# A change to a kernel

A Trainium2 kernel in raw Bass. Each change is traced through the code before it is run; then its result is given, and at the end why.

## The inputs

The reference program's inputs, by name, type and shape:

~~~text
x: float32 [64, 256, 256]
ctx_1024: float32 [64, 77, 256]
mask_BxSxS2_ik0: int32 [64, 256, 77]
g_xattn: float32 [1]
g_ffn: float32 [1]
L0_xattn_W: float32 [256, 256]
L0_xattn_b: float32 [256]
L0_ffn_weight: float32 [256, 256]
~~~

## The kernel

This version passes the check below.

~~~python
from contextlib import ExitStack
import concourse.bass as bass
from concourse import mybir
F32 = mybir.dt.float32
F32R = mybir.dt.float32r
I32 = mybir.dt.int32
ALU = mybir.AluOpType
ACT = mybir.ActivationFunctionType
AX = mybir.AxisListType
P = 128
R = 4
EPS = 1e-5
NEG = -1e9
DMA = 16
def flamingo_block(nc: bass.Bass, x: bass.AP, ctx: bass.AP, mask: bass.AP, g_xattn: bass.AP,
                   g_ffn: bass.AP, w_q: bass.AP, b_q: bass.AP, w_ffn: bass.AP, out: bass.AP):
    NB, S, D = x.shape
    K = ctx.shape[1]
    T = S // P
    C = D // P
    assert T == 2 and C == 2 and K <= P and NB % R == 0 and R * K <= 512 and T * D <= 512
    x_rows = x.rearrange("b (p j) d -> b p j d", j=T)
    out_rows = out.rearrange("b (p j) d -> b p j d", j=T)
    mask_rows = mask.rearrange("b (p j) k -> b p j k", j=T)
    ctx_keys = ctx.rearrange("b k d -> k b d")
    with ExitStack() as stack:
        def sb(name, shape, dt=F32):
            return stack.enter_context(nc.sbuf_tensor(name, shape, dt))
        def ps(name, shape):
            return stack.enter_context(nc.psum_tensor(name, shape, F32))
        def sem(name):
            return stack.enter_context(nc.semaphore(name))
        ident = sb("ident", [P, P])
        wq_raw = sb("wq_raw", [P, C, D])
        wq_c = sb("wq_c", [P, C, D])
        wf_raw = sb("wf_raw", [P, C, D])
        wf_pos = sb("wf_pos", [P, C, D])
        wf_sign = sb("wf_sign", [P, C, D])
        wf_c = sb("wf_c", [P, C, D])
        wf_t = sb("wf_t", [P, C, D], F32R)
        row_sum = sb("row_sum", [P, 2 * C])
        row_mean = sb("row_mean", [P, 2 * C])
        bq_col = sb("bq_col", [P, C])
        g_raw = sb("g_raw", [P, 2])
        g_tanh = sb("g_tanh", [P, 2])
        gate_attn = sb("gate_attn", [P, T])
        gate_ffn = sb("gate_ffn", [P, T])
        minus_half = sb("minus_half", [P, T])
        eps = sb("eps", [P, T])
        x_in = sb("x_in", [P, R, T, D])
        mask_in = sb("mask_in", [P, R, T, K], I32)
        ctx_v = sb("ctx_v", [K, R, D])
        ctx_q = sb("ctx_q", [K, R, D])
        ctx_t = sb("ctx_t", [P, C, R, K])
        m_sb = sb("m_sb", [P, C, R, K])
        nb_ctx = sb("nb_ctx", [K, R])
        xs = sb("xs", [P, 2, T, D])
        x_t = sb("x_t", [P, 2, C, S])
        l_t = sb("l_t", [K, 2, S])
        neg_mask = sb("neg_mask", [P, 2, T, K])
        neg_l = sb("neg_l", [P, 2, T, K])
        neg_max = sb("neg_max", [P, R, T])
        prob = sb("prob", [P, 2, T, K])
        prob_sum = sb("prob_sum", [P, R, T])
        recip = sb("recip", [P, R, T])
        c1 = sb("c1", [P, R, T])
        p_t = sb("p_t", [K, 2, S])
        x1 = sb("x1", [P, R, T, D])
        x1_hi = sb("x1_hi", [P, 2, C, S], F32R)
        x1_lo = sb("x1_lo", [P, 2, C, S], F32R)
        st1 = sb("st1", [P, 2, T, 6])
        mv1 = sb("mv1", [P, R, T, 2])
        ve1 = sb("ve1", [P, R, T])
        rstd1 = sb("rstd1", [P, R, T])
        st2 = sb("st2", [P, 2, T, 6])
        mv2 = sb("mv2", [P, R, T, 2])
        ve2 = sb("ve2", [P, R, T])
        rstd2 = sb("rstd2", [P, R, T])
        c2 = sb("c2", [P, R, T])
        y = sb("y", [P, R, T, D])
        xt_ps = ps("xt_ps", [P, C, S])
        ctx_ps = ps("ctx_ps", [P, 512])
        lt_ps = ps("lt_ps", [P, 512])
        row_ps = ps("row_ps", [P, 512])
        pt_ps = ps("pt_ps", [P, 512])
        pv_ps = ps("pv_ps", [P, T, D])
        x1t_ps = ps("x1t_ps", [P, C, S])
        ffn_ps = ps("ffn_ps", [P, T, D])
        const_loaded = sem("const_loaded")
        ident_ready = sem("ident_ready")
        half_ready = sem("half_ready")
        gate_ready = sem("gate_ready")
        tanh_ready = sem("tanh_ready")
        prep_step = sem("prep_step")
        wq_ready = sem("wq_ready")
        wf_ready = sem("wf_ready")
        wft_psum = sem("wft_psum")
        wft_ready = sem("wft_ready")
        x_loaded = [sem(f"x_loaded{r}") for r in range(R)]
        mask_loaded = [sem(f"mask_loaded{r}") for r in range(R)]
        ctxv_loaded = [sem(f"ctxv_loaded{r}") for r in range(R)]
        ctxq_loaded = sem("ctxq_loaded")
        y_stored = [sem(f"y_stored{r}") for r in range(R)]
        stats1_part = sem("stats1_part")
        stats1_done = sem("stats1_done")
        ve1_done = sem("ve1_done")
        rstd1_done = sem("rstd1_done")
        xs_done = sem("xs_done")
        negmask_done = sem("negmask_done")
        xt_psum = sem("xt_psum")
        xt_done = sem("xt_done")
        lt_psum = sem("lt_psum")
        lt_done = sem("lt_done")
        row_psum = sem("row_psum")
        logits_done = sem("logits_done")
        exp_done = sem("exp_done")
        pt_psum = sem("pt_psum")
        pt_done = sem("pt_done")
        recip_done = sem("recip_done")
        c1_done = sem("c1_done")
        pv_psum = sem("pv_psum")
        x1_done = sem("x1_done")
        stats2_part = sem("stats2_part")
        stats2_done = sem("stats2_done")
        ve2_done = sem("ve2_done")
        rstd2_done = sem("rstd2_done")
        c2_done = sem("c2_done")
        x1t_psum = sem("x1t_psum")
        hi_done = sem("hi_done")
        lo_done = sem("lo_done")
        ffn_psum = sem("ffn_psum")
        y_done = sem("y_done")
        ctx_psum = sem("ctx_psum")
        ctx_done = sem("ctx_done")
        def at_least(eng, s, value):
            if not isinstance(value, int) or value > 0:
                eng.wait_ge(s, value)
        def landed(t0, n):
            return t0 * (DMA // R) + DMA * (n // R + 1)
        def exists(t0, n):
            return not isinstance(t0, int) or 0 <= t0 + n < NB
        FIRST = R
        LAST = NB - R
        END = NB + 3
        def pipeline(eng, slot):
            for t in range(FIRST):
                slot(t - t % R, t % R)
            with eng.Fori(FIRST // R, LAST // R) as group:
                for r in range(R):
                    slot(group * R, r)
            for t in range(LAST, END):
                slot(t - t % R, t % R)
        block = stack.enter_context(nc.Block())
        @block.sync
        def _(sp):
            def load(t0, n):
                i = n % R
                sp.dma_start(x_in[:, i], x_rows[t0 + n]).then_inc(x_loaded[i], DMA)
                sp.dma_start(mask_in[:, i], mask_rows[t0 + n]).then_inc(mask_loaded[i], DMA)
                sp.dma_start(ctx_v[:, i], ctx_keys[:, t0 + n]).then_inc(ctxv_loaded[i], DMA)
            sp.dma_start(ctx_q[:], ctx_keys[:, 0:R]).then_inc(ctxq_loaded, DMA)
            sp.dma_start(wq_raw[:], w_q.rearrange("(c p) i -> p c i", c=C)).then_inc(const_loaded, DMA)
            sp.dma_start(x_in[:, 0], x_rows[0]).then_inc(x_loaded[0], DMA)
            sp.dma_start(bq_col[:], b_q.rearrange("(c p) -> p c", c=C),
                         allow_slow_non_contiguous=True).then_inc(const_loaded, DMA)
            sp.dma_start(g_raw[:, 0:1], g_xattn.partition_broadcast(P)).then_inc(const_loaded, DMA)
            sp.dma_start(g_raw[:, 1:2], g_ffn.partition_broadcast(P)).then_inc(const_loaded, DMA)
            sp.dma_start(wf_raw[:], w_ffn.rearrange("(c p) i -> p c i", c=C)).then_inc(const_loaded, DMA)
            sp.dma_start(mask_in[:, 0], mask_rows[0]).then_inc(mask_loaded[0], DMA)
            sp.dma_start(ctx_v[:, 0], ctx_keys[:, 0]).then_inc(ctxv_loaded[0], DMA)
            for n in range(1, R - 1):
                load(0, n)
            def slot(t0, r):
                t = t0 + r
                if r == 0 and exists(t0, R):
                    sp.wait_ge(ctx_psum, t + 2)
                    sp.dma_start(ctx_q[:], ctx_keys[:, bass.ds(t0 + R, R)]).then_inc(ctxq_loaded, DMA)
                if exists(t0, r - 3):
                    i = (r - 3) % R
                    at_least(sp, y_done, t - 2)
                    sp.dma_start(out_rows[t - 3], y[:, i]).then_inc(y_stored[i], DMA)
                if exists(t0, r + 3):
                    at_least(sp, x1_done, t)
                    at_least(sp, pv_psum, t)
                    at_least(sp, negmask_done, t)
                    load(t0, r + 3)
            pipeline(sp, slot)
            for i in range(R):
                sp.wait_ge(y_stored[i], DMA * (NB // R))
        @block.gpsimd
        def _(pool):
            pool.memset(ident[:], 0.0).then_inc(ident_ready, 1)
            pool.memset(minus_half[:], -0.5).then_inc(half_ready, 1)
            pool.memset(eps[:], EPS).then_inc(half_ready, 1)
            pool.wait_ge(ident_ready, 1)
            pool.affine_select(out=ident[:], in_=ident[:], compare_op=ALU.not_equal, fill=1.0, base=0,
                               pattern=[[-1, P]], channel_multiplier=1).then_inc(ident_ready, 1)
            pool.wait_ge(half_ready, 2)
            def add_eps(mv, ve, i, k, stats, ve_done):
                pool.wait_ge(stats, k)
                pool.tensor_tensor(ve[:, i], mv[:, i, :, 1], eps[:], ALU.add).then_inc(ve_done, 1)
            def power(ve, res, i, k, ve_done, res_done):
                pool.wait_ge(ve_done, k)
                pool.tensor_tensor(res[:, i], ve[:, i], minus_half[:], ALU.pow).then_inc(res_done, 1)
            def negmask(n):
                pool.tensor_scalar(neg_mask[:, n % 2], mask_in[:, n % R], -1.0, NEG, ALU.add,
                                   ALU.mult).then_inc(negmask_done, 1)
            add_eps(mv1, ve1, 0, 1, stats1_done, ve1_done)
            power(ve1, rstd1, 0, 1, ve1_done, rstd1_done)
            add_eps(mv1, ve1, 1, 2, stats1_done, ve1_done)
            power(ve1, rstd1, 1, 2, ve1_done, rstd1_done)
            pool.wait_ge(mask_loaded[0], DMA)
            negmask(0)
            pool.wait_ge(gate_ready, 2)
            def slot(t0, r):
                t = t0 + r
                if exists(t0, r + 1):
                    at_least(pool, logits_done, t)
                    pool.wait_ge(mask_loaded[(r + 1) % R], landed(t0, r + 1))
                if exists(t0, r + 1) and exists(t0, r - 1):
                    add_eps(mv1, ve1, (r + 1) % R, t + 2, stats1_done, ve1_done)
                if exists(t0, r + 1):
                    negmask(r + 1)
                if exists(t0, r + 1) and exists(t0, r - 1):
                    power(ve1, rstd1, (r + 1) % R, t + 2, ve1_done, rstd1_done)
                if exists(t0, r - 2):
                    i = (r - 2) % R
                    add_eps(mv2, ve2, i, t - 1, stats2_done, ve2_done)
                    power(ve2, rstd2, i, t - 1, ve2_done, rstd2_done)
                    pool.wait_ge(rstd2_done, t - 1)
                    pool.tensor_tensor(c2[:, i], rstd2[:, i], gate_ffn[:], ALU.mult).then_inc(c2_done, 1)
            pipeline(pool, slot)
        @block.scalar
        def _(act):
            def scale_rows(t0, n):
                i = n % R
                act.wait_ge(rstd1_done, t0 + n + 1)
                act.wait_ge(x_loaded[i], landed(t0, n))
                at_least(act, xt_psum, t0 + n - 1)
                for j in range(T):
                    ins = act.activation(xs[:, n % 2, j], x_in[:, i, j], ACT.Copy,
                                         scale=rstd1[:, i, j:j + 1])
                ins.then_inc(xs_done, 1)
            def keys_step(half, count):
                act.wait_ge(ctx_psum, count)
                act.activation(ctx_t[:, :, 2 * half:2 * half + 2, :],
                               ctx_ps[:, 0:C * 2 * K].rearrange("p (c b k) -> p c b k", c=C, b=2),
                               ACT.Copy).then_inc(ctx_done, 1)
            def m_step(c, count):
                act.wait_ge(ctx_psum, count)
                if c == 0:
                    act.activation(nb_ctx[:], ctx_ps[0:K, R * K:R * K + R], ACT.Copy, scale=-1.0)
                act.activation(m_sb[:, c], ctx_ps[:, 0:R * K].rearrange("p (b k) -> p b k", b=R),
                               ACT.Copy).then_inc(ctx_done, 1)
            act.wait_ge(const_loaded, 5 * DMA)
            act.activation(g_tanh[:], g_raw[:], ACT.Tanh).then_inc(tanh_ready, 1)
            keys_step(0, 1)
            keys_step(1, 2)
            m_step(0, 3)
            scale_rows(0, 0)
            act.wait_ge(wft_psum, 1)
            act.activation(wf_t[:], ffn_ps[:], ACT.Copy).then_inc(wft_ready, 1)
            def slot(t0, r):
                t = t0 + r
                if exists(t0, r):
                    act.wait_ge(xt_psum, t + 1)
                    at_least(act, lt_psum, t - 1)
                    act.activation(x_t[:, r % 2], xt_ps[:], ACT.Copy).then_inc(xt_done, 1)
                if r == 0 and exists(t0, r):
                    m_step(1, t + 4)
                if r in (1, 2) and exists(t0, R):
                    keys_step(r - 1, t + 4)
                if exists(t0, r - 1):
                    act.wait_ge(pt_psum, t)
                    at_least(act, pv_psum, t - 2)
                    act.activation(p_t[:, (r - 1) % 2], pt_ps[0:K, 0:S], ACT.Copy).then_inc(pt_done, 1)
                if exists(t0, r - 2):
                    act.wait_ge(x1t_psum, t - 1)
                    at_least(act, ffn_psum, t - 3)
                    act.activation(x1_hi[:, r % 2], x1t_ps[:], ACT.Copy).then_inc(hi_done, 1)
                if exists(t0, r):
                    act.wait_ge(lt_psum, t + 1)
                    at_least(act, row_psum, t - 1)
                    act.activation(l_t[:, r % 2], lt_ps[0:K, 0:S], ACT.Identity, scale=-1.0,
                                   bias=nb_ctx[:, r:r + 1]).then_inc(lt_done, 1)
                if exists(t0, r + 1):
                    scale_rows(t0, r + 1)
                if r == 3 and exists(t0, R):
                    m_step(0, t + 4)
                if exists(t0, r):
                    act.wait_ge(logits_done, t + 1)
                    at_least(act, pt_psum, t - 1)
                    for j in range(T):
                        ins = act.activation(prob[:, r % 2, j], neg_l[:, r % 2, j], ACT.Exp, scale=-1.0,
                                             bias=neg_max[:, r, j:j + 1],
                                             accum_out=prob_sum[:, r, j:j + 1])
                    ins.then_inc(exp_done, 1)
            pipeline(act, slot)
        @block.vector
        def _(dve):
            def moments(src, st, i, n, part):
                for j in range(T):
                    ins = dve.bn_stats(st[:, n % 2, j], src[:, i, j])
                ins.then_inc(part, 1)
            def combine(st, mv, i, n, done):
                for j in range(T):
                    ins = dve.bn_aggr(mv[:, i, j], st[:, n % 2, j])
                ins.then_inc(done, 1)
            def stats1(n):
                dve.wait_ge(x_loaded[n], DMA)
                moments(x_in, st1, n, n, stats1_part)
                dve.wait_ge(stats1_part, n + 1)
                combine(st1, mv1, n, n, stats1_done)
            step = [0]
            def prepared(ins):
                step[0] += 1
                ins.then_inc(prep_step, 1)
                return step[0]
            dve.wait_ge(const_loaded, 5 * DMA)
            dve.wait_ge(prep_step, prepared(dve.tensor_reduce(row_sum[:, 0:C], wq_raw[:], AX.X, ALU.add)))
            dve.wait_ge(prep_step, prepared(dve.tensor_scalar(row_mean[:, 0:C], row_sum[:, 0:C], 1.0 / D,
                                                              None, ALU.mult)))
            for c in range(C):
                ins = dve.tensor_scalar(wq_c[:, c], wq_raw[:, c], row_mean[:, c:c + 1], None, ALU.subtract)
            ins.then_inc(wq_ready, 1)
            stats1(0)
            stats1(1)
            dve.wait_ge(prep_step, prepared(dve.tensor_scalar(wf_pos[:], wf_raw[:], 0.0, None, ALU.is_gt)))
            dve.wait_ge(prep_step, prepared(dve.tensor_scalar(wf_sign[:], wf_raw[:], 0.0, None, ALU.is_lt)))
            dve.wait_ge(prep_step, prepared(dve.tensor_tensor(wf_sign[:], wf_pos[:], wf_sign[:],
                                                              ALU.subtract)))
            dve.wait_ge(prep_step, prepared(dve.tensor_reduce(row_sum[:, C:2 * C], wf_sign[:], AX.X, ALU.add)))
            dve.wait_ge(prep_step, prepared(dve.tensor_scalar(row_mean[:, C:2 * C], row_sum[:, C:2 * C],
                                                              1.0 / D, None, ALU.mult)))
            for c in range(C):
                ins = dve.tensor_scalar(wf_c[:, c], wf_sign[:, c], row_mean[:, C + c:C + c + 1], None,
                                        ALU.subtract)
            ins.then_inc(wf_ready, 1)
            dve.wait_ge(tanh_ready, 1)
            for j in range(T):
                dve.tensor_copy(gate_attn[:, j:j + 1], g_tanh[:, 0:1])
                ins = dve.tensor_copy(gate_ffn[:, j:j + 1], g_tanh[:, 1:2])
                ins.then_inc(gate_ready, 1)
            def slot(t0, r):
                t = t0 + r
                if exists(t0, r + 1) and exists(t0, r - 1):
                    dve.wait_ge(stats1_part, t + 2)
                if exists(t0, r - 3):
                    i = (r - 3) % R
                    dve.wait_ge(ffn_psum, t - 2)
                    dve.wait_ge(c2_done, t - 2)
                    if exists(t0, r - 7):
                        dve.wait_ge(y_stored[i], landed(t0, r - 7))
                    for j in range(T):
                        ins = dve.scalar_tensor_tensor(out=y[:, i, j], in0=ffn_ps[:, j],
                                                       scalar=c2[:, i, j:j + 1], in1=x1[:, i, j],
                                                       op0=ALU.mult, op1=ALU.add)
                    ins.then_inc(y_done, 1)
                if exists(t0, r + 1) and exists(t0, r - 1):
                    combine(st1, mv1, (r + 1) % R, r + 1, stats1_done)
                if exists(t0, r - 2):
                    dve.wait_ge(x1_done, t - 1)
                    moments(x1, st2, (r - 2) % R, r, stats2_part)
                if exists(t0, r - 1):
                    i = (r - 1) % R
                    dve.wait_ge(exp_done, t)
                    dve.reciprocal(recip[:, i], prob_sum[:, i]).then_inc(recip_done, 1)
                if exists(t0, r - 2):
                    dve.wait_ge(stats2_part, t - 1)
                    dve.wait_ge(hi_done, t - 1)
                    dve.tensor_tensor(x1_lo[:, r % 2], x1t_ps[:], x1_hi[:, r % 2].bitcast(F32),
                                      ALU.subtract).then_inc(lo_done, 1)
                    combine(st2, mv2, (r - 2) % R, r, stats2_done)
                if exists(t0, r):
                    dve.wait_ge(row_psum, t + 1)
                    dve.wait_ge(negmask_done, t + 1)
                    at_least(dve, exp_done, t - 1)
                if exists(t0, r - 1):
                    i = (r - 1) % R
                    dve.wait_ge(recip_done, t)
                    dve.tensor_tensor(c1[:, i], recip[:, i], gate_attn[:], ALU.mult).then_inc(c1_done, 1)
                if exists(t0, r):
                    for j in range(T):
                        ins = dve.tensor_tensor_reduce(out=neg_l[:, r % 2, j],
                                                       in0=row_ps[:, j * K:(j + 1) * K],
                                                       in1=neg_mask[:, r % 2, j], scale=1.0, scalar=3.0e38,
                                                       op0=ALU.add, op1=ALU.min,
                                                       accum_out=neg_max[:, r, j:j + 1])
                    ins.then_inc(logits_done, 1)
                if exists(t0, r - 1):
                    i = (r - 1) % R
                    dve.wait_ge(pv_psum, t)
                    dve.wait_ge(c1_done, t)
                    for j in range(T):
                        ins = dve.scalar_tensor_tensor(out=x1[:, i, j], in0=pv_ps[:, j],
                                                       scalar=c1[:, i, j:j + 1], in1=x_in[:, i, j],
                                                       op0=ALU.mult, op1=ALU.add)
                    ins.then_inc(x1_done, 1)
                if exists(t0, r + 2):
                    dve.wait_ge(x_loaded[(r + 2) % R], landed(t0, r + 2))
                    moments(x_in, st1, (r + 2) % R, r, stats1_part)
            pipeline(dve, slot)
        @block.tensor
        def _(pe):
            def keys_step(half, count):
                at_least(pe, ctx_done, count - 1)
                for c in range(C):
                    for b in range(2):
                        at = (c * 2 + b) * K
                        ins = pe.transpose(ctx_ps[:, at:at + K],
                                           ctx_q[:, 2 * half + b, c * P:(c + 1) * P], ident[0:K, 0:K])
                ins.then_inc(ctx_psum, 1)
            def m_step(c, count):
                pe.wait_ge(ctx_done, count - 1)
                if c == 0:
                    for b in range(R):
                        for o in range(C):
                            pe.matmul(ctx_ps[0:K, R * K + b:R * K + b + 1], ctx_t[:, o, b],
                                      bq_col[:, o:o + 1], start=(o == 0), stop=(o == C - 1))
                for o in range(C):
                    ins = pe.matmul(ctx_ps[:, 0:R * K], wq_c[:, o, c * P:(c + 1) * P],
                                    ctx_t[:, o].rearrange("p b k -> p (b k)"),
                                    start=(o == 0), stop=(o == C - 1))
                ins.then_inc(ctx_psum, 1)
            pe.wait_ge(ident_ready, 2)
            pe.wait_ge(ctxq_loaded, DMA)
            keys_step(0, 1)
            keys_step(1, 2)
            pe.wait_ge(const_loaded, 5 * DMA)
            pe.wait_ge(wq_ready, 1)
            m_step(0, 3)
            pe.wait_ge(wf_ready, 1)
            for i in range(C):
                for o in range(C):
                    ins = pe.transpose(ffn_ps[:, i, o * P:(o + 1) * P], wf_c[:, o, i * P:(i + 1) * P],
                                       ident[:])
            ins.then_inc(wft_psum, 1)
            pe.wait_ge(wft_ready, 1)
            def slot(t0, r):
                t = t0 + r
                if exists(t0, r):
                    pe.wait_ge(xs_done, t + 1)
                    at_least(pe, xt_done, t)
                    for c in range(C):
                        for j in range(T):
                            ins = pe.transpose(xt_ps[:, c, j * P:(j + 1) * P],
                                               xs[:, r % 2, j, c * P:(c + 1) * P], ident[:])
                    ins.then_inc(xt_psum, 1)
                if r == 0 and exists(t0, r):
                    m_step(1, t + 4)
                if r in (1, 2) and exists(t0, R):
                    pe.wait_ge(ctxq_loaded, landed(t0, R))
                    keys_step(r - 1, t + 4)
                if exists(t0, r - 1):
                    pe.wait_ge(exp_done, t)
                    at_least(pe, pt_done, t - 1)
                    for j in range(T):
                        ins = pe.transpose(pt_ps[0:K, j * P:(j + 1) * P], prob[:, (r - 1) % 2, j], ident[:])
                    ins.then_inc(pt_psum, 1)
                if exists(t0, r - 2):
                    pe.wait_ge(x1_done, t - 1)
                    at_least(pe, lo_done, t - 2)
                    for c in range(C):
                        for j in range(T):
                            ins = pe.transpose(x1t_ps[:, c, j * P:(j + 1) * P],
                                               x1[:, (r - 2) % R, j, c * P:(c + 1) * P], ident[:])
                    ins.then_inc(x1t_psum, 1)
                if exists(t0, r):
                    pe.wait_ge(xt_done, t + 1)
                    if r == 0:
                        pe.wait_ge(ctx_done, t + 4)
                    at_least(pe, lt_done, t)
                    for c in range(C):
                        ins = pe.matmul(lt_ps[0:K, 0:S], m_sb[:, c, r], x_t[:, r % 2, c],
                                        start=(c == 0), stop=(c == C - 1))
                    ins.then_inc(lt_psum, 1)
                if exists(t0, r - 1):
                    i = (r - 1) % R
                    pe.wait_ge(pt_done, t)
                    pe.wait_ge(ctxv_loaded[i], landed(t0, r - 1))
                    at_least(pe, x1_done, t - 1)
                    for j in range(T):
                        ins = pe.matmul(pv_ps[:, j], p_t[:, (r - 1) % 2, j * P:(j + 1) * P], ctx_v[:, i],
                                        start=True, stop=True)
                    ins.then_inc(pv_psum, 1)
                if exists(t0, r):
                    pe.wait_ge(lt_done, t + 1)
                    at_least(pe, logits_done, t)
                    for j in range(T):
                        ins = pe.transpose(row_ps[:, j * K:(j + 1) * K], l_t[:, r % 2, j * P:(j + 1) * P],
                                           ident[0:K, 0:K])
                    ins.then_inc(row_psum, 1)
                if r == 3 and exists(t0, R):
                    m_step(0, t + 4)
                if exists(t0, r - 2):
                    pe.wait_ge(lo_done, t - 1)
                    at_least(pe, y_done, t - 2)
                    for j in range(T):
                        for n, part in enumerate((x1_hi, x1_lo)):
                            for c in range(C):
                                ins = pe.matmul(ffn_ps[:, j], part[:, r % 2, c, j * P:(j + 1) * P],
                                                wf_t[:, c], start=(n == 0 and c == 0),
                                                stop=(n == 1 and c == C - 1))
                    ins.then_inc(ffn_psum, 1)
            pipeline(pe, slot)
_INS = ["x", "ctx_1024", "mask_BxSxS2_ik0", "g_xattn", "g_ffn", "L0_xattn_W", "L0_xattn_b", "L0_ffn_weight"]
def kernel(**inputs):
    import numpy as _np
    import concourse.bacc as _bacc
    from concourse import mybir as _mybir
    from concourse.bass_utils import run_bass_kernel_spmd as _run
    nc = _bacc.Bacc("TRN2", target_bir_lowering=False, num_devices=1)
    arrays, args = {}, []
    for name in _INS:
        a = _np.ascontiguousarray(inputs[name])
        arrays[f"in_{name}_dram"] = a
        args.append(nc.dram_tensor(f"in_{name}_dram", a.shape, _mybir.dt.from_np(a.dtype), kind="ExternalInput").ap())
    out = nc.dram_tensor("out_0_dram", inputs["x"].shape, _mybir.dt.float32, kind="ExternalOutput").ap()
    flamingo_block(nc, *args, out)
    r = _run(nc, [arrays], core_ids=[0])
    return r.results[0]["out_0_dram"]
~~~

## The check

Each version is built for the chip and then run in the instruction-level simulator with its race detector on. The run must end, and the outputs must be finite and agree with the reference within bounds. A version can fail by a data race, a semaphore race, a deadlock, NaN or inf, wrong values, a read of memory that it has not written, or a refusal by the build. The simulator fills memory that was never written with NaN and refuses most reads of bytes that still belong to an earlier tile.

## Change 1, to the kernel above

~~~diff
--- before.py
+++ after.py
@@ -47,13 +47,13 @@
         gate_ffn = sb("gate_ffn", [P, T])
         minus_half = sb("minus_half", [P, T])
         eps = sb("eps", [P, T])
+        one = sb("one", [P, T])
         x_in = sb("x_in", [P, R, T, D])
         mask_in = sb("mask_in", [P, R, T, K], I32)
         ctx_v = sb("ctx_v", [K, R, D])
         ctx_q = sb("ctx_q", [K, R, D])
-        ctx_t = sb("ctx_t", [P, C, R, K])
+        ctx_t = sb("ctx_t", [P, C, 2, K])
         m_sb = sb("m_sb", [P, C, R, K])
-        nb_ctx = sb("nb_ctx", [K, R])
         xs = sb("xs", [P, 2, T, D])
         x_t = sb("x_t", [P, 2, C, S])
         l_t = sb("l_t", [K, 2, S])
@@ -72,11 +72,14 @@
         mv1 = sb("mv1", [P, R, T, 2])
         ve1 = sb("ve1", [P, R, T])
         rstd1 = sb("rstd1", [P, R, T])
+        mr1 = sb("mr1", [P, R, T])
+        shift1 = sb("shift1", [P, R, T])
         st2 = sb("st2", [P, 2, T, 6])
         mv2 = sb("mv2", [P, R, T, 2])
         ve2 = sb("ve2", [P, R, T])
         rstd2 = sb("rstd2", [P, R, T])
         c2 = sb("c2", [P, R, T])
+        ffn_scaled = sb("ffn_scaled", [P, 2, D])
         y = sb("y", [P, R, T, D])
         xt_ps = ps("xt_ps", [P, C, S])
         ctx_ps = ps("ctx_ps", [P, 512])
@@ -99,12 +102,14 @@
         x_loaded = [sem(f"x_loaded{r}") for r in range(R)]
         mask_loaded = [sem(f"mask_loaded{r}") for r in range(R)]
         ctxv_loaded = [sem(f"ctxv_loaded{r}") for r in range(R)]
-        ctxq_loaded = sem("ctxq_loaded")
+        ctxq_loaded = [sem(f"ctxq_loaded{h}") for h in range(R // 2)]
         y_stored = [sem(f"y_stored{r}") for r in range(R)]
         stats1_part = sem("stats1_part")
         stats1_done = sem("stats1_done")
         ve1_done = sem("ve1_done")
         rstd1_done = sem("rstd1_done")
+        mr1_done = sem("mr1_done")
+        shift1_done = sem("shift1_done")
         xs_done = sem("xs_done")
         negmask_done = sem("negmask_done")
         xt_psum = sem("xt_psum")
@@ -129,7 +134,9 @@
         hi_done = sem("hi_done")
         lo_done = sem("lo_done")
         ffn_psum = sem("ffn_psum")
+        ffn_scaled_done = sem("ffn_scaled_done")
         y_done = sem("y_done")
+        y_last_done = sem("y_last_done")
         ctx_psum = sem("ctx_psum")
         ctx_done = sem("ctx_done")
         def at_least(eng, s, value):
@@ -158,7 +165,7 @@
                 sp.dma_start(x_in[:, i], x_rows[t0 + n]).then_inc(x_loaded[i], DMA)
                 sp.dma_start(mask_in[:, i], mask_rows[t0 + n]).then_inc(mask_loaded[i], DMA)
                 sp.dma_start(ctx_v[:, i], ctx_keys[:, t0 + n]).then_inc(ctxv_loaded[i], DMA)
-            sp.dma_start(ctx_q[:], ctx_keys[:, 0:R]).then_inc(ctxq_loaded, DMA)
+            sp.dma_start(ctx_q[:, 0:2], ctx_keys[:, 0:2]).then_inc(ctxq_loaded[0], DMA)
             sp.dma_start(wq_raw[:], w_q.rearrange("(c p) i -> p c i", c=C)).then_inc(const_loaded, DMA)
             sp.dma_start(x_in[:, 0], x_rows[0]).then_inc(x_loaded[0], DMA)
             sp.dma_start(bq_col[:], b_q.rearrange("(c p) -> p c", c=C),
@@ -168,16 +175,19 @@
             sp.dma_start(wf_raw[:], w_ffn.rearrange("(c p) i -> p c i", c=C)).then_inc(const_loaded, DMA)
             sp.dma_start(mask_in[:, 0], mask_rows[0]).then_inc(mask_loaded[0], DMA)
             sp.dma_start(ctx_v[:, 0], ctx_keys[:, 0]).then_inc(ctxv_loaded[0], DMA)
-            for n in range(1, R - 1):
-                load(0, n)
+            load(0, 1)
+            sp.dma_start(ctx_q[:, 2:4], ctx_keys[:, 2:4]).then_inc(ctxq_loaded[1], DMA)
+            load(0, 2)
             def slot(t0, r):
                 t = t0 + r
-                if r == 0 and exists(t0, R):
-                    sp.wait_ge(ctx_psum, t + 2)
-                    sp.dma_start(ctx_q[:], ctx_keys[:, bass.ds(t0 + R, R)]).then_inc(ctxq_loaded, DMA)
+                if r % 2 == 0 and exists(t0, r + 4):
+                    sp.wait_ge(ctx_psum, 2 * t + 1)
+                    sp.dma_start(ctx_q[:, r:r + 2],
+                                 ctx_keys[:, bass.ds(t + 4, 2)]).then_inc(ctxq_loaded[r // 2], DMA)
                 if exists(t0, r - 3):
                     i = (r - 3) % R
                     at_least(sp, y_done, t - 2)
+                    at_least(sp, y_last_done, t - 2)
                     sp.dma_start(out_rows[t - 3], y[:, i]).then_inc(y_stored[i], DMA)
                 if exists(t0, r + 3):
                     at_least(sp, x1_done, t)
@@ -192,10 +202,11 @@
             pool.memset(ident[:], 0.0).then_inc(ident_ready, 1)
             pool.memset(minus_half[:], -0.5).then_inc(half_ready, 1)
             pool.memset(eps[:], EPS).then_inc(half_ready, 1)
+            pool.memset(one[:], 1.0).then_inc(half_ready, 1)
             pool.wait_ge(ident_ready, 1)
             pool.affine_select(out=ident[:], in_=ident[:], compare_op=ALU.not_equal, fill=1.0, base=0,
                                pattern=[[-1, P]], channel_multiplier=1).then_inc(ident_ready, 1)
-            pool.wait_ge(half_ready, 2)
+            pool.wait_ge(half_ready, 3)
             def add_eps(mv, ve, i, k, stats, ve_done):
                 pool.wait_ge(stats, k)
                 pool.tensor_tensor(ve[:, i], mv[:, i, :, 1], eps[:], ALU.add).then_inc(ve_done, 1)
@@ -205,27 +216,40 @@
             def negmask(n):
                 pool.tensor_scalar(neg_mask[:, n % 2], mask_in[:, n % R], -1.0, NEG, ALU.add,
                                    ALU.mult).then_inc(negmask_done, 1)
-            add_eps(mv1, ve1, 0, 1, stats1_done, ve1_done)
-            power(ve1, rstd1, 0, 1, ve1_done, rstd1_done)
-            add_eps(mv1, ve1, 1, 2, stats1_done, ve1_done)
-            power(ve1, rstd1, 1, 2, ve1_done, rstd1_done)
+            def shift(i, k):
+                pool.wait_ge(rstd1_done, k)
+                pool.tensor_tensor(mr1[:, i], mv1[:, i, :, 0], rstd1[:, i], ALU.mult).then_inc(mr1_done, 1)
+                pool.wait_ge(mr1_done, k)
+                pool.tensor_tensor(shift1[:, i], one[:], mr1[:, i], ALU.subtract).then_inc(shift1_done, 1)
+            for n in range(2):
+                add_eps(mv1, ve1, n, n + 1, stats1_done, ve1_done)
+                power(ve1, rstd1, n, n + 1, ve1_done, rstd1_done)
+                shift(n, n + 1)
             pool.wait_ge(mask_loaded[0], DMA)
             negmask(0)
             pool.wait_ge(gate_ready, 2)
             def slot(t0, r):
                 t = t0 + r
-                if exists(t0, r + 1):
-                    at_least(pool, logits_done, t)
-                    pool.wait_ge(mask_loaded[(r + 1) % R], landed(t0, r + 1))
                 if exists(t0, r + 1) and exists(t0, r - 1):
                     add_eps(mv1, ve1, (r + 1) % R, t + 2, stats1_done, ve1_done)
+                    power(ve1, rstd1, (r + 1) % R, t + 2, ve1_done, rstd1_done)
+                    shift((r + 1) % R, t + 2)
+                if exists(t0, r - 3):
+                    i = (r - 3) % R
+                    pool.wait_ge(ffn_scaled_done, t - 2)
+                    if exists(t0, r - 7):
+                        pool.wait_ge(y_stored[i], landed(t0, r - 7))
+                    pool.tensor_tensor(y[:, i, T - 1], ffn_scaled[:, (r - 3) % 2], x1[:, i, T - 1],
+                                       ALU.add).then_inc(y_last_done, 1)
+                if exists(t0, r + 1):
+                    pool.wait_ge(mask_loaded[(r + 1) % R], landed(t0, r + 1))
+                    at_least(pool, logits_done, t)
+                if exists(t0, r - 2):
+                    add_eps(mv2, ve2, (r - 2) % R, t - 1, stats2_done, ve2_done)
                 if exists(t0, r + 1):
                     negmask(r + 1)
-                if exists(t0, r + 1) and exists(t0, r - 1):
-                    power(ve1, rstd1, (r + 1) % R, t + 2, ve1_done, rstd1_done)
                 if exists(t0, r - 2):
                     i = (r - 2) % R
-                    add_eps(mv2, ve2, i, t - 1, stats2_done, ve2_done)
                     power(ve2, rstd2, i, t - 1, ve2_done, rstd2_done)
                     pool.wait_ge(rstd2_done, t - 1)
                     pool.tensor_tensor(c2[:, i], rstd2[:, i], gate_ffn[:], ALU.mult).then_inc(c2_done, 1)
@@ -234,29 +258,27 @@
         def _(act):
             def scale_rows(t0, n):
                 i = n % R
-                act.wait_ge(rstd1_done, t0 + n + 1)
+                act.wait_ge(shift1_done, t0 + n + 1)
                 act.wait_ge(x_loaded[i], landed(t0, n))
                 at_least(act, xt_psum, t0 + n - 1)
                 for j in range(T):
-                    ins = act.activation(xs[:, n % 2, j], x_in[:, i, j], ACT.Copy,
-                                         scale=rstd1[:, i, j:j + 1])
+                    ins = act.activation(xs[:, n % 2, j], x_in[:, i, j], ACT.Identity,
+                                         scale=rstd1[:, i, j:j + 1], bias=shift1[:, i, j:j + 1])
                 ins.then_inc(xs_done, 1)
-            def keys_step(half, count):
+            def keys_step(count):
                 act.wait_ge(ctx_psum, count)
-                act.activation(ctx_t[:, :, 2 * half:2 * half + 2, :],
-                               ctx_ps[:, 0:C * 2 * K].rearrange("p (c b k) -> p c b k", c=C, b=2),
+                act.activation(ctx_t[:], ctx_ps[:, 0:C * 2 * K].rearrange("p (c b k) -> p c b k", c=C, b=2),
                                ACT.Copy).then_inc(ctx_done, 1)
-            def m_step(c, count):
+            def m_step(c, pair, count):
                 act.wait_ge(ctx_psum, count)
-                if c == 0:
-                    act.activation(nb_ctx[:], ctx_ps[0:K, R * K:R * K + R], ACT.Copy, scale=-1.0)
-                act.activation(m_sb[:, c], ctx_ps[:, 0:R * K].rearrange("p (b k) -> p b k", b=R),
-                               ACT.Copy).then_inc(ctx_done, 1)
+                act.activation(m_sb[:, c, 2 * pair:2 * pair + 2],
+                               ctx_ps[:, 0:2 * K].rearrange("p (b k) -> p b k", b=2),
+                               ACT.Copy).then_inc(ctx_done, c + 1)
             act.wait_ge(const_loaded, 5 * DMA)
             act.activation(g_tanh[:], g_raw[:], ACT.Tanh).then_inc(tanh_ready, 1)
-            keys_step(0, 1)
-            keys_step(1, 2)
-            m_step(0, 3)
+            keys_step(1)
+            m_step(0, 0, 2)
+            m_step(1, 0, 4)
             scale_rows(0, 0)
             act.wait_ge(wft_psum, 1)
             act.activation(wf_t[:], ffn_ps[:], ACT.Copy).then_inc(wft_ready, 1)
@@ -266,10 +288,10 @@
                     act.wait_ge(xt_psum, t + 1)
                     at_least(act, lt_psum, t - 1)
                     act.activation(x_t[:, r % 2], xt_ps[:], ACT.Copy).then_inc(xt_done, 1)
-                if r == 0 and exists(t0, r):
-                    m_step(1, t + 4)
-                if r in (1, 2) and exists(t0, R):
-                    keys_step(r - 1, t + 4)
+                if r % 2 == 0 and exists(t0, r + 2):
+                    keys_step(2 * t + 5)
+                if r % 2 == 1 and exists(t0, r + 1):
+                    m_step(1, (r // 2 + 1) % 2, 2 * t + 6)
                 if exists(t0, r - 1):
                     act.wait_ge(pt_psum, t)
                     at_least(act, pv_psum, t - 2)
@@ -278,15 +300,21 @@
                     act.wait_ge(x1t_psum, t - 1)
                     at_least(act, ffn_psum, t - 3)
                     act.activation(x1_hi[:, r % 2], x1t_ps[:], ACT.Copy).then_inc(hi_done, 1)
+                if exists(t0, r - 3):
+                    act.wait_ge(c2_done, t - 2)
+                    act.wait_ge(y_done, t - 2)
+                    at_least(act, y_last_done, t - 4)
+                    act.activation(ffn_scaled[:, (r - 3) % 2], ffn_ps[:, T - 1], ACT.Copy,
+                                   scale=c2[:, (r - 3) % R, T - 1:T]).then_inc(ffn_scaled_done, 1)
                 if exists(t0, r):
                     act.wait_ge(lt_psum, t + 1)
                     at_least(act, row_psum, t - 1)
-                    act.activation(l_t[:, r % 2], lt_ps[0:K, 0:S], ACT.Identity, scale=-1.0,
-                                   bias=nb_ctx[:, r:r + 1]).then_inc(lt_done, 1)
+                    act.activation(l_t[:, r % 2], lt_ps[0:K, 0:S], ACT.Copy,
+                                   scale=-1.0).then_inc(lt_done, 1)
                 if exists(t0, r + 1):
                     scale_rows(t0, r + 1)
-                if r == 3 and exists(t0, R):
-                    m_step(0, t + 4)
+                if r % 2 == 0 and exists(t0, r + 2):
+                    m_step(0, (r // 2 + 1) % 2, 2 * t + 6)
                 if exists(t0, r):
                     act.wait_ge(logits_done, t + 1)
                     at_least(act, pt_psum, t - 1)
@@ -318,6 +346,8 @@
                 return step[0]
             dve.wait_ge(const_loaded, 5 * DMA)
             dve.wait_ge(prep_step, prepared(dve.tensor_reduce(row_sum[:, 0:C], wq_raw[:], AX.X, ALU.add)))
+            dve.wait_ge(prep_step, prepared(dve.tensor_tensor(row_sum[:, 0:C], row_sum[:, 0:C], bq_col[:],
+                                                              ALU.subtract)))
             dve.wait_ge(prep_step, prepared(dve.tensor_scalar(row_mean[:, 0:C], row_sum[:, 0:C], 1.0 / D,
                                                               None, ALU.mult)))
             for c in range(C):
@@ -345,26 +375,25 @@
                 t = t0 + r
                 if exists(t0, r + 1) and exists(t0, r - 1):
                     dve.wait_ge(stats1_part, t + 2)
+                if exists(t0, r - 1):
+                    dve.wait_ge(exp_done, t)
+                    dve.reciprocal(recip[:, (r - 1) % R], prob_sum[:, (r - 1) % R]).then_inc(recip_done, 1)
+                if exists(t0, r + 1) and exists(t0, r - 1):
+                    combine(st1, mv1, (r + 1) % R, r + 1, stats1_done)
                 if exists(t0, r - 3):
                     i = (r - 3) % R
                     dve.wait_ge(ffn_psum, t - 2)
                     dve.wait_ge(c2_done, t - 2)
                     if exists(t0, r - 7):
                         dve.wait_ge(y_stored[i], landed(t0, r - 7))
-                    for j in range(T):
+                    for j in range(T - 1):
                         ins = dve.scalar_tensor_tensor(out=y[:, i, j], in0=ffn_ps[:, j],
                                                        scalar=c2[:, i, j:j + 1], in1=x1[:, i, j],
                                                        op0=ALU.mult, op1=ALU.add)
                     ins.then_inc(y_done, 1)
-                if exists(t0, r + 1) and exists(t0, r - 1):
-                    combine(st1, mv1, (r + 1) % R, r + 1, stats1_done)
                 if exists(t0, r - 2):
                     dve.wait_ge(x1_done, t - 1)
                     moments(x1, st2, (r - 2) % R, r, stats2_part)
-                if exists(t0, r - 1):
-                    i = (r - 1) % R
-                    dve.wait_ge(exp_done, t)
-                    dve.reciprocal(recip[:, i], prob_sum[:, i]).then_inc(recip_done, 1)
                 if exists(t0, r - 2):
                     dve.wait_ge(stats2_part, t - 1)
                     dve.wait_ge(hi_done, t - 1)
@@ -391,6 +420,7 @@
                     i = (r - 1) % R
                     dve.wait_ge(pv_psum, t)
                     dve.wait_ge(c1_done, t)
+                    at_least(dve, y_last_done, t - 4)
                     for j in range(T):
                         ins = dve.scalar_tensor_tensor(out=x1[:, i, j], in0=pv_ps[:, j],
                                                        scalar=c1[:, i, j:j + 1], in1=x_in[:, i, j],
@@ -402,33 +432,28 @@
             pipeline(dve, slot)
         @block.tensor
         def _(pe):
-            def keys_step(half, count):
+            def keys_step(pair, count):
                 at_least(pe, ctx_done, count - 1)
                 for c in range(C):
                     for b in range(2):
                         at = (c * 2 + b) * K
                         ins = pe.transpose(ctx_ps[:, at:at + K],
-                                           ctx_q[:, 2 * half + b, c * P:(c + 1) * P], ident[0:K, 0:K])
+                                           ctx_q[:, 2 * pair + b, c * P:(c + 1) * P], ident[0:K, 0:K])
                 ins.then_inc(ctx_psum, 1)
             def m_step(c, count):
-                pe.wait_ge(ctx_done, count - 1)
-                if c == 0:
-                    for b in range(R):
-                        for o in range(C):
-                            pe.matmul(ctx_ps[0:K, R * K + b:R * K + b + 1], ctx_t[:, o, b],
-                                      bq_col[:, o:o + 1], start=(o == 0), stop=(o == C - 1))
+                pe.wait_ge(ctx_done, count)
                 for o in range(C):
-                    ins = pe.matmul(ctx_ps[:, 0:R * K], wq_c[:, o, c * P:(c + 1) * P],
+                    ins = pe.matmul(ctx_ps[:, 0:2 * K], wq_c[:, o, c * P:(c + 1) * P],
                                     ctx_t[:, o].rearrange("p b k -> p (b k)"),
                                     start=(o == 0), stop=(o == C - 1))
-                ins.then_inc(ctx_psum, 1)
+                ins.then_inc(ctx_psum, c + 1)
             pe.wait_ge(ident_ready, 2)
-            pe.wait_ge(ctxq_loaded, DMA)
+            pe.wait_ge(ctxq_loaded[0], DMA)
             keys_step(0, 1)
-            keys_step(1, 2)
             pe.wait_ge(const_loaded, 5 * DMA)
             pe.wait_ge(wq_ready, 1)
-            m_step(0, 3)
+            m_step(0, 1)
+            m_step(1, 2)
             pe.wait_ge(wf_ready, 1)
             for i in range(C):
                 for o in range(C):
@@ -446,11 +471,11 @@
                             ins = pe.transpose(xt_ps[:, c, j * P:(j + 1) * P],
                                                xs[:, r % 2, j, c * P:(c + 1) * P], ident[:])
                     ins.then_inc(xt_psum, 1)
-                if r == 0 and exists(t0, r):
-                    m_step(1, t + 4)
-                if r in (1, 2) and exists(t0, R):
-                    pe.wait_ge(ctxq_loaded, landed(t0, R))
-                    keys_step(r - 1, t + 4)
+                if r % 2 == 0 and exists(t0, r + 2):
+                    pe.wait_ge(ctxq_loaded[(r // 2 + 1) % 2], landed(t0, r + 2))
+                    keys_step((r // 2 + 1) % 2, 2 * t + 5)
+                if r % 2 == 1 and exists(t0, r + 1):
+                    m_step(1, 2 * t + 4)
                 if exists(t0, r - 1):
                     pe.wait_ge(exp_done, t)
                     at_least(pe, pt_done, t - 1)
@@ -467,8 +492,8 @@
                     ins.then_inc(x1t_psum, 1)
                 if exists(t0, r):
                     pe.wait_ge(xt_done, t + 1)
-                    if r == 0:
-                        pe.wait_ge(ctx_done, t + 4)
+                    if r % 2 == 0:
+                        pe.wait_ge(ctx_done, 2 * t + 4)
                     at_least(pe, lt_done, t)
                     for c in range(C):
                         ins = pe.matmul(lt_ps[0:K, 0:S], m_sb[:, c, r], x_t[:, r % 2, c],
@@ -490,11 +515,12 @@
                         ins = pe.transpose(row_ps[:, j * K:(j + 1) * K], l_t[:, r % 2, j * P:(j + 1) * P],
                                            ident[0:K, 0:K])
                     ins.then_inc(row_psum, 1)
-                if r == 3 and exists(t0, R):
-                    m_step(0, t + 4)
+                if r % 2 == 0 and exists(t0, r + 2):
+                    m_step(0, 2 * t + 5)
                 if exists(t0, r - 2):
                     pe.wait_ge(lo_done, t - 1)
                     at_least(pe, y_done, t - 2)
+                    at_least(pe, ffn_scaled_done, t - 2)
                     for j in range(T):
                         for n, part in enumerate((x1_hi, x1_lo)):
                             for c in range(C):
~~~

### Trace

1. The hunks, in the diff's order.
- Buffers: `one`, `mr1`, `shift1`, `ffn_scaled` [P,2,D] added; `ctx_t` holds 2 batches; `nb_ctx` removed.
- Semaphores: `ctxq_loaded` becomes two; `mr1_done`, `shift1_done`, `ffn_scaled_done`, `y_last_done` added.
- SP: `ctx_q` is loaded in pairs; the store also waits on `y_last_done`.
- Pool: memset of `one`, `half_ready` 3, `shift`, the add for `y[:, i, 1]`, slot reordered.
- ACT: `xs` by Identity with bias; new counts on `ctx_psum` and `ctx_done` with `c + 1` increments; `ffn_scaled` read from `ffn_ps[:, 1]`; `l_t` loses its bias.
- DVE: `bq_col` subtracted from `row_sum`; reciprocal and `combine` moved up; `y` for j=0 only; new wait before `x1`.
- PE: bias matmuls removed; keys and m steps per pair; new wait before the `ffn_ps` matmuls.

2. Is the bias still in the logits? `xs` = x·rstd + (1 − mean·rstd) = xn + 1, and xn sums to zero over D. `wq_c[o,i]` = W[o,i] − (rowsum_o − b_o)/D. The xn part gives Σ xn·W, since the constant term cancels. The ones part gives rowsum_o − (rowsum_o − b_o) = b_o. So the query is W·xn + b, and `scale=-1.0` keeps the sign of `l_t`. `bq_col` is [P,C] like `row_sum[:, 0:C]`, landed under `const_loaded` 80, and the new instruction has a `prep_step` wait on both sides.

3. Counts on `ctx_psum` (PE) and `ctx_done` (ACT), which run alike. Prologue: keys 1, m0 2, m1 4. Even slot t: keys 2t+5, m0 2t+6. The odd slot after it adds 2, giving 2t+8.
- t=0: PE keys waits `ctx_done` 4; ACT waits 5; PE m0 waits 5; ACT waits 6.
- t=1: PE m1 waits 6; ACT waits 2·1+6 = 8.
- t=2: keys waits 8, and the `lt_ps` matmul waits 2·2+4 = 8.
- t=4: waits 12, 13, 13, 14; t=5 waits 14, then 16.
- Tail: the last keys step is at t=NB−4, the last m1 at NB−3 reaches 2NB, and slot NB−2 waits 2(NB−2)+4 = 2NB.
Every waited value is one the counter stops at, and PE and ACT alternate strictly on the `ctx_ps` bank.

4. Are `m_sb` and `ctx_t` overwritten early? At even t ACT writes pair `(r // 2 + 1) % 2`, last read by the `lt_ps` matmuls of batches t−2 and t−1. Those precede the m0 matmul on PE. The Trainium skill, TensorE: Matmul & The Clock Gate, states that matmuls end in program order, so `ctx_psum` 2t+6 covers them. By the same rule 2t+5 follows the m1 matmul that last read `ctx_t`. Pair 0 is written in the prologue and pair 1 in slots 0 and 1, before slot 2 reads it.

5. `ctx_q`. The load at even t writes pair r//2, last read by the keys step of slot t−2, count 2(t−2)+5 = 2t+1, which is the SP wait; t=0 waits 1. PE at r=0 waits pair 1 at 4·t0+16: 16 from the prologue, 32 at t0=4 after the load of slot 2. At r=2 it waits pair 0 at 4·t0+32: 32 after slot 0. Each semaphore has one DMA in flight. The last load, t=NB−6, reads batches NB−2 and NB−1, in bounds.

6. The increment of 2. The Trainium skill, Trainium Kernel Development and Optimization, lists compute semaphores as incrementing by 1, and `then_inc(ctx_psum, c + 1)` gives 2 at c=1. The builder's check on that argument is not among the printed lines. This stays an open build risk, not a finding.

7. The `ffn_ps` bank: [P,2,256] fp32 is 2 KiB, one bank, now read by DVE and ACT. The Trainium skill, PSUM — Partial Sum Buffer, warns that two readers on one bank collide even at disjoint columns. For batch t−3, DVE waits `ffn_psum` t−2 and raises `y_done` to t−2. ACT has `act.wait_ge(y_done, t - 2)`, so it reads after DVE and after the matmuls. PE rewrites the bank after `y_done` t−2 and `ffn_scaled_done` t−2. At t=3 all three values are 1; at t=2 `at_least` skips 0. The next DVE read follows the next `ffn_psum`. The three engines take turns.

8. The Pool add, all operands in SBUF.
- `ffn_scaled[:, (r-3)%2]` is read after `ffn_scaled_done` t−2 and rewritten two batches later under `y_last_done` t−4.
- `x1[:, i, 1]` is ordered through `x1_done`, `x1t_psum`, `lo_done`, `ffn_psum`, `y_done`, `ffn_scaled_done`. DVE overwrites batch t−5 with t−1 only after `y_last_done` t−4.
- `y[:, i, 1]` waits `y_stored[i]`; t0=4, r=0 gives 16−16 = 0; t0=NB, r=0 gives 4NB−16, the store of batch NB−7.
- The store at t=NB+2 waits NB on both counters, and both reach it.
- `c2` of batch t−6 was read by ACT and DVE before `ffn_scaled_done` t−2, which Pool waits on ahead of its `c2` write.

9. `shift`. `mr1` waits `rstd1_done` k and `shift1` waits `mr1_done` k; `one` is covered by `half_ready` 3. `shift1_done` is 2 after the prologue and t+2 in slot t≥1, which `scale_rows(t0, r + 1)` waits. The `logits_done` wait no longer stands before the `rstd1` write. Is ACT's read for batch t−3 still ordered? Pool waits `stats1_done` t+2, which DVE raises after the moved `dve.wait_ge(exp_done, t)`, and that exp follows ACT's earlier slots whose `xs_done` fed it. The same `exp_done` t follows `shift1_done` t+1, so `mv1`, `mr1` and `st1` are free when rewritten. `negmask` keeps both its waits.

10. The moved reciprocal keeps `exp_done` t, and `c1` keeps `recip_done` t. `recip` of batch t−5 was read before a `c1_done` that DVE waited on.

11. Is there a cycle in slot t? DVE's `combine` and `y` need only values from slot t−1 or earlier, among them `exp_done` t, `ffn_psum` t−2, `c2_done` t−2. ACT's `ffn_scaled` needs those and `x1t_psum` t−1, which rests on `x1_done` t−1. Pool's `shift` needs only DVE's `combine` and comes before Pool's wait on ACT. DVE's logits need `negmask_done` t+1 from Pool slot t−1. PE's last block needs `lo_done` t−1 and `ffn_scaled_done` t−2, neither of which waits on it. In the prologue `wq_ready` precedes `stats1(0)` and PE m1 waits only on ACT's first m copy. Every wait is met. Inside the loop t−4 is at least 0.

12. Weighing. No race, unmet wait, unwritten read or algebraic error follows from the printed lines, and SBUF growth is about 2 KiB. The increment of 2 is the remaining doubt, as a possible refusal. The riskiest new access is ACT's read of `ffn_ps[:, T - 1]`, closed by `act.wait_ge(y_done, t - 2)` before it and `at_least(pe, ffn_scaled_done, t - 2)` after it. The version is expected to pass.

Verdict before the run: it passes the check (chance of passing: 76 in 100).

### Result

The version passed the check.

## Why change 1 passed

A near version failed with a data race:

~~~text
PsumBankConflict: PSUM bank conflict (core 0): Activation READ(ffn_ps) and the earlier DVE READ(ffn_ps) both use PSUM bank 7, partitions 0-31, and nothing orders them: the earlier instruction is DVE instruction #63 and engine Activation is only synchronized with DVE instructions through #57.
[cut]
~~~

From that version to this one:

~~~diff
--- before.py
+++ after.py
@@ -242,14 +242,16 @@
                     pool.tensor_tensor(y[:, i, T - 1], ffn_scaled[:, (r - 3) % 2], x1[:, i, T - 1],
                                        ALU.add).then_inc(y_last_done, 1)
+                if exists(t0, r + 1):
+                    pool.wait_ge(mask_loaded[(r + 1) % R], landed(t0, r + 1))
+                    at_least(pool, logits_done, t)
+                if exists(t0, r - 2):
+                    add_eps(mv2, ve2, (r - 2) % R, t - 1, stats2_done, ve2_done)
+                if exists(t0, r + 1):
+                    negmask(r + 1)
                 if exists(t0, r - 2):
                     i = (r - 2) % R
-                    add_eps(mv2, ve2, i, t - 1, stats2_done, ve2_done)
                     power(ve2, rstd2, i, t - 1, ve2_done, rstd2_done)
                     pool.wait_ge(rstd2_done, t - 1)
                     pool.tensor_tensor(c2[:, i], rstd2[:, i], gate_ffn[:], ALU.mult).then_inc(c2_done, 1)
-                if exists(t0, r + 1):
-                    pool.wait_ge(mask_loaded[(r + 1) % R], landed(t0, r + 1))
-                    at_least(pool, logits_done, t)
-                    negmask(r + 1)
             pipeline(pool, slot)
         @block.scalar
@@ -301,5 +303,5 @@
                 if exists(t0, r - 3):
                     act.wait_ge(c2_done, t - 2)
-                    act.wait_ge(ffn_psum, t - 2)
+                    act.wait_ge(y_done, t - 2)
                     at_least(act, y_last_done, t - 4)
                     act.activation(ffn_scaled[:, (r - 3) % 2], ffn_ps[:, T - 1], ACT.Copy,
~~~

The change gives `ffn_ps` a second reader inside the loop. `ffn_ps` is [P,2,256] fp32, 2 KiB per partition, which is one bank. DVE now reads `ffn_ps[:, 0]` for `y`, and ACT reads `ffn_ps[:, T - 1]` for `ffn_scaled`.

The deciding rule comes from the Trainium skill, PSUM — Partial Sum Buffer: two engines on one bank and quadrant collide, read against read, even at disjoint columns. The message applies the same rule.

The near version had `act.wait_ge(ffn_psum, t - 2)`. DVE waits on that same count, so one PE increment released both readers and nothing ordered them. The message names "Activation READ(ffn_ps) and the earlier DVE READ(ffn_ps)" in bank 7. DVE instruction #63 is likely the `scalar_tensor_tensor` writing `y[:, i, 0]`.

This version has `act.wait_ge(y_done, t - 2)`. DVE raises `y_done` on that instruction, after its own wait on `ffn_psum` t−2, so ACT follows both the matmuls and DVE's read. The other hunk only reorders Pool work, which never touches `ffn_ps` and puts nothing after that DVE read. `at_least(pe, ffn_scaled_done, t - 2)` holds the next matmuls until ACT finishes.

In the original kernel DVE was the only reader in the loop. ACT's prologue copy into `wf_t` was ordered through `wft_ready`, which PE waits on before raising `ffn_psum`. Behaviour on a chip: not run.

The trace in hindsight. Step 7 decided it: it found the two readers of the single `ffn_ps` bank and closed the risk with `act.wait_ge(y_done, t - 2)`, the line that the near version lacked. Step 12 named that access as the riskiest. No step on order or values is found false. Step 12's "SBUF growth is about 2 KiB" counts only the added buffers: `ctx_t` shrinks by 16·K bytes per partition and `nb_ctx` goes, so the net growth is smaller; the verdict does not rest on it.

Step 6 rested on a builder check that is not printed and left it open. The result settles it for the build and the simulator: `then_inc(ctx_psum, c + 1)` with an increment of 2 is accepted, although the skill page cited there lists compute increments of 1. On a chip this is not run. The pass also agrees with the bias algebra of step 2 within the check's bounds.

To carry over. When a change splits the evacuation of a one-bank PSUM tensor between ScalarE and VectorE and both read the same quadrant, check that one reader is ordered after the other, for example by a wait on the other reader's completion count, not only on the matmul's. Check also that TensorE's next write is ordered after both readers.
